# Three-layer, three-hop graph convolution network with a final layer norm

A Trainium2 kernel in raw Bass, and a series of changes to it. Each change is traced through the code, then its result is given.

The kernel turns the edge list into a dense count matrix A8. The vector engine writes one-hot tiles OB and OK in a ring of three (`onehots`), the tensor engine multiplies them into groups of five column blocks in two alternating PSUM banks (`build`), and the scalar engine copies each group into fp8 (`columns`). Each of three layers then runs projections and hops k = 3, 2, 1, 0 over 25 row tiles, with features and weights held as a high and a low fp16 part; a P item handles an accumulator and a V item writes the next hop's operand. Hop (0, 2) runs while A8 is still being built, and `trailing` fixes how the scalar and the vector engine place the group items ("B") between P and V. Counting semaphores order the engines: s_ob (one-hots ready), s_vis (group built), s_ev (group copied), s_ps, s_a1 and s_d1 (accumulator steps), s_a2 and s_v (V parts). A final verdict sets a flag that sends all engines to a general path when the input leaves the safe range.

## The inputs

The reference program's inputs, by name, type and shape:

~~~text
x: float32 [3125, 256]
src: int32 [50000]
dst: int32 [50000]
edge_type_8: int32 [50000]
L0_gnn_W1: float32 [4, 256, 256]
L0_gnn_b1: float32 [256]
L0_gnn_W2: float32 [4, 256, 256]
L0_gnn_b2: float32 [256]
L0_gnn_W3: float32 [4, 256, 256]
L0_gnn_b3: float32 [256]
~~~

## The kernel

This version passes the check below. Parts that the changes do not touch are left out, as marked.

~~~python
from contextlib import ExitStack
import concourse.bass as bass
from concourse import mybir
P = 128
N = 3125
E = 50000
F = 256
NT = 25
NP = NT * P
TAIL = N - (NT - 1) * P
GD = 4
GS = 5
GW = GS * GD
NW = -(-N // GD)
NG = -(-NW // GS)
NQ = 3
QW = 7
JW = QW * P
HP = 125
HN = N // HP
CHUNK = ((0, 2), (2, 4), (4, 7))
KEYS = NT * GD
WIN = 128
GRAN = 16
BV = 8
NB = -(-NW // BV)
NO = 3
CST = 14
WQ, WT, WP = 3, 10, 15
AHEAD = 4
AQ = (0, 1, 2, 3)
AL = (3, 8, 12, 16, 20, 23)
FAR = 10000.0
RB = 4
SC = 2048.0
SV = 16.0
EPS = 1e-5
HALF = 64
XL = 2 * NT + 16
NCH = -(-E // P)
PT = 9
LOW = 2.0 ** -10
HIGH = 60000.0
AMAX = 87.5
NAM = 4 * NT
ALU = mybir.AluOpType
ACT = mybir.ActivationFunctionType
AX = mybir.AxisListType
F32 = mybir.dt.float32
F16 = mybir.dt.float16
F8 = mybir.dt.float8e4
I32 = mybir.dt.int32
I16 = mybir.dt.int16
U8 = mybir.dt.uint8
def rows(t):
    return P if t < NT - 1 else TAIL
def schedule():
    out = [("T", 0, 0), ("T", 0, 1)]
    for t in range(NT):
        if t + 2 < NT:
            out.append(("T", 0, t + 2))
        out.append(("P", 0, 3, t))
    for L in range(3):
        for k in (2, 1, 0):
            for t in range(NT):
                out.append(("P", L, k, t))
                if k == 0 and L < 2:
                    if t >= 1:
                        out.append(("T", L + 1, t - 1))
                    if t >= 2:
                        out.append(("P", L + 1, 3, t - 2))
        if L < 2:
            out.append(("P", L + 1, 3, NT - 2))
# ... lines 74 to 76 left out
def general_path(nc, x, edges, Ws, bb, vd, out, A8, bank, cst, dg, w, g, lnb, identf, onesf, S, s_msg):
# ... lines 78 to 80 left out
    def take(n, dt=F32):
        v = region[:, at[0]:at[0] + 4 * n].bitcast(dt)
        at[0] += 4 * n
        return v
# ... lines 85 to 97 left out
    def op(name, fn, inc=1):
        line.append((name, fn, inc))
    def loop(fns, lp):
        line.append(("loop", fns, lp))
    def opened(e):
        e.sem_inc(S["s_ld"], 1)
        e.sem_inc(S["s_turn"], 1)
# ... lines 105 to 115 left out
    DG = bank[7]
    op("pe", lambda e: e.matmul(DG[:, 0:NT], oh[:, 0:P], oh[:, 0:NT], start=True, stop=False, skip_group_check=True))
    loops = [0]
    def deg_dve(e, i, n0):
        e.wait_ge(S["s_ld"], i + n0 + 1)
        e.tensor_scalar(oh[:, 0:P], iot[:, 0:P], dlo[:, bass.ds(i, 1)], None, ALU.is_equal)
        e.tensor_scalar(oh[:, P:P + NT], iot[:, 0:NT], dhi[:, bass.ds(i, 1)], None,
                        ALU.is_equal).then_inc(S["s_lp"], 1)
    def deg_pe(e, i, n0):
        e.wait_ge(S["s_lp"], i + n0 + 1)
        e.matmul(DG[:, 0:NT], oh[:, 0:P], oh[:, P:P + NT], start=False, stop=False,
                 skip_group_check=True).then_inc(S["s_ld"], 1)
    loop({"dve": deg_dve, "pe": deg_pe}, 0)
    op("dve", lambda e: e.tensor_copy(dg[:, 0, :], DG[:, 0:NT]))
    op("dve", lambda e: e.tensor_scalar(dg[:, 1, :], dg[:, 0, :], 1.0, None, ALU.max))
    op("act", lambda e: e.activation(dg[:, 2, :], dg[:, 1, :], ACT.Sqrt))
    op("dve", lambda e: e.reciprocal(dg[:, 3, :], dg[:, 1, :]))
    op("dve", lambda e: e.tensor_scalar(dg[:, 4, :], dg[:, 0, :], 1.0, None, ALU.min))
# ... lines 134 to 141 left out
    def turned(t):
        for c in range(2):
            op("pe", lambda e, c=c: e.transpose(bank[6][:, c * P:(c + 1) * P], gt[:, c * P:(c + 1) * P],
                                                identf[:, :]))
        op("dve", lambda e: e.tensor_copy(gTs[:, :, t * P:(t + 1) * P],
                                          bank[6][:, 0:F].rearrange("p (c m) -> p c m", c=2)))
    def project(L, k, t, acc, first):
        for c in range(2):
            op("pe", lambda e, c=c: e.matmul(acc, gTs[:, c, t * P:(t + 1) * P], Wf[:, c, k, :],
                                             start=(first and c == 0), stop=False, skip_group_check=True))
    def v_out(t, acc, b):
        op("dve", lambda e: e.tensor_scalar(wt, acc, cst[:, 0, t:t + 1], None, ALU.mult))
        op("sp", lambda e: e.dma_start(vd[b][t * P:(t + 1) * P, :], wt), 16)
# ... lines 155 to 159 left out
    for L in range(3):
# ... lines 161 to 167 left out
        for k in (2, 1, 0):
            for q in range(NQ):
# ... lines 170 to 174 left out
                loops[0] += 1
                def hop_dve(e, i, n0, q=q):
                    e.wait_ge(S["s_ld"], i + n0 + 1)
                    e.tensor_copy(smi[:, 0:1], srcI[:, bass.ds(i, 1)])
                    e.tensor_scalar(sm[:, 0:1], dstF[:, bass.ds(i, 1)], float(-q * PT * P), None,
                                    ALU.add).then_inc(S["s_lp"], 1)
                    e.wait_ge(S["s_lp"], 2 * i + n0 + n0 - NCH + 1)
                    e.tensor_scalar(oh, iot, sm[:, 0:1], None, ALU.is_equal).then_inc(S["s_lp"], 1)
                def hop_pool(e, i, n0, ms=s_msg[loops[0] - 1], src=vd[(k + 1) % 2 if k < 2 else 1]):
                    e.wait_ge(S["s_lp"], 2 * i + n0 + n0 - NCH + 1)
                    e.sem_inc(S["s_pl"], 1)
                    e.indirect_dma_start(msg, None, src[:, :],
                                         bass.IndirectOffsetOnAxis(ap=smi[:, 0:1], axis=0)).then_inc(ms, 16)
                def hop_pe(e, i, n0, ms=s_msg[loops[0] - 1], tiles=tiles, accs=accs):
                    e.wait_ge(S["s_lp"], 2 * i + n0 + n0 - NCH + 2)
                    e.wait_ge(ms, i * 16 + 16)
                    for n, t in enumerate(tiles):
                        mm = e.matmul(accs[t], oh[:, n * P:(n + 1) * P], msg, start=False, stop=False,
                                      skip_group_check=True)
                    mm.then_inc(S["s_ld"], 1)
                loop({"dve": hop_dve, "pool": hop_pool, "pe": hop_pe}, loops[0])
                for t in tiles:
# ... lines 197 to 214 left out
                    op("dve", lambda e: e.tensor_scalar(ln[:, 7:8], ln[:, 7:8], EPS, None, ALU.add))
                    op("act", lambda e: e.activation(ln[:, 8:9], ln[:, 7:8], ACT.Sqrt))
                    op("dve", lambda e: e.reciprocal(ln[:, 9:10], ln[:, 8:9]))
                    op("dve", lambda e: e.scalar_tensor_tensor(ln[:, 10:11], ln[:, 9:10], ln[:, 7:8], ln[:, 8:9],
# ... lines 219 to 247 left out
def groups_of(t):
    last = [-1] + [min(NG - 1, (P * (i + 1) - 1) // GW) for i in range(NT)]
    return list(range(last[t] + 1, last[t + 1] + 1)) if t < NT else []
def trailing(sched, empty, split):
    out = []
    held = None
    for it in sched:
        if it[0] == "T":
            out.append(it)
            continue
        L, k, t = it[1:]
        if k == 2 and held:
            out.append(held)
            held = None
        if (L, k) == (0, 2):
            gs = [("B", gi) for gi in groups_of(t + 1)]
            before = ("P", 0, 2, t - 1), ("V", 0, 2, t - 1)
            out += (gs[:empty] + ([before[0]] if t else []) + gs[empty:split] + ([before[1]] if t else [])
                    + gs[split:])
            if t == NT - 1:
                out += [it, ("V",) + it[1:]]
            continue
        out.append(it)
        if held:
            out.append(held)
        held = ("V",) + it[1:] if k > 0 else None
        if held and (L, k) != (0, 3):
            out.append(held)
            held = None
    return out
def bass_tag_gnn_layernorm(nc, x, table, heads, edges, Ws, bs, vd, degd, out):
    SCHED = schedule()
    pe_no, v_no, t_no = {}, {}, {}
    for it in SCHED:
        if it[0] == "T":
            t_no[it[1:]] = len(t_no)
# ... lines 284 to 289 left out
    with ExitStack() as ctx:
        def sb(name, shape, dt):
            return ctx.enter_context(nc.sbuf_tensor(name, shape, dt))
        def ps(name, shape, dt):
            return ctx.enter_context(nc.psum_tensor(name, shape, dt))
        def sem(name):
            return ctx.enter_context(nc.semaphore(name))
        A8 = sb("A8", [P, NT, NP], F8)
        V = [sb(f"V{i}", [P, NT, 512], F16) for i in range(2)]
        AT = sb("AT", [P, NP], F16)
        gT = sb("gT", [P, NT, 2, 2, P], F16)
        Whl = sb("Whl", [P, 3, 2, 4, 512], F16)
        bb = sb("bb", [P, 3, F], F32)
        identf = sb("identf", [P, P], F32)
        stat = sb("stat", [P, 12 * NT + 3], F32)
        ast = sb("ast", [P, NAM], F32)
        ones16 = sb("ones16", [P, 2], F16)
        thS = sb("thS", [P, GD + 1], F32)
        cS = sb("cS", [P, len(AQ), GD + 1], F32)
        cD = sb("cD", [P, len(AQ), GD], F32)
# ... lines 310 to 322 left out
        flag = sb("flag", [1, 2], I32)
        onesf = sb("onesf", [P, 2], F32)
        v1 = V[1][:, :, :].rearrange("p a b -> p (a b)")
        Wraw = v1[:, 0:4096].bitcast(F32).rearrange("p (m n) -> p m n", m=8)
        Wsc = v1[:, 4096:8192].bitcast(F32).rearrange("p (m n) -> p m n", m=8)
        w12 = Whl[:, 1:3, :, :, :].rearrange("p l c k n -> p (l c k n)")
        OB = w12[:, 0:NO * P * BV].rearrange("p (r j v) -> p r j v", r=NO, v=BV)
        OK = w12[:, 3072:3072 + NO * KEYS * BV].rearrange("p (r j v) -> p r j v", r=NO, v=BV)
        iotaB = w12[:, 5472:5472 + P * BV].rearrange("p (j v) -> p j v", v=BV)
        KKb = w12[:, 6496:6496 + NB * BV]
        KBb = w12[:, 7280:7280 + NB * BV]
        v0 = V[0][:, :, :].rearrange("p a b -> p (a b)")
        g1 = gT[:, :, :, :, :].rearrange("p a b c d -> p (a b c d)")
        LT = ([v0[:, i * JW:(i + 1) * JW] for i in range(14)] + [g1[:, i * JW:(i + 1) * JW] for i in range(10)]
              + [AT[:, 0:JW]])
        iotaJ = AT[:, JW:2 * JW]
        G = g1[:, 8960:8960 + 4 * JW].bitcast(I32).rearrange("p (q s e) -> p q s e", q=QW, s=2)
# ... lines 340 to 356 left out
        PB = [bank[bank_of[e]] for e in range(len(p_of))]
        TB = bank[3:5]
        BB = bank[5:7]
        names = ("s_h s_w s_b s_cst s_cnt s_idx s_gat s_wk s_ki s_kt s_kb s_ka s_lt s_la s_hs s_vis s_ev s_ob s_dw s_dr s_dz s_dt s_wq s_wi s_deg s_dg s_sq s_cs "
                 "s_whi s_wp s_x s_ps s_a1 s_d1 s_a2 s_v s_gx s_g s_tp s_th s_tl s_z s_ln s_sd s_o s_dd s_st s_ck s_pk s_flag s_turn s_lp s_ld s_pl s_at s_sg s_dl").split()
        S = {n: sem(n) for n in names}
        t2 = w[:, 2:4, :]
# ... lines 364 to 367 left out
        block = ctx.enter_context(nc.Block())
        general = general_path(nc, x, edges, Ws, bb, vd, out, A8, bank, cst, dg, w, g, lnb, identf, onesf, S, s_msg)
        def ending(eng, name):
            eng.wait_ge(S["s_flag"], 1)
            bad = eng.value_load(flag[0:1, 0:1], min_val=0, max_val=1)
            with eng.If(bad != 0):
                general(eng, name)
        @block.sync
        def _(sp):
            def store(t):
                sp.wait_ge(S["s_o"], t + 1)
                sp.dma_start(out[t * P:t * P + rows(t), :], g[0:rows(t), t % RB, :]).then_inc(s_ol[t % RB], 16)
            sp.dma_start(hI, heads.rearrange("(p i) -> p i", i=HN)).then_inc(S["s_h"], 16)
            for c in range(2):
                sp.dma_start(Wraw[:, 4 * c:4 * c + 4, :], Ws[0][:, c * P:(c + 1) * P, :].rearrange("k f n -> f k n"))\
                  .then_inc(S["s_w"], 16)
            for i in range(RB):
                sp.dma_start(xr[:, i, :], x[i * P:(i + 1) * P, :]).then_inc(s_xl[i], 16)
            for L in range(3):
                sp.dma_start(bb[:, L, :], bs[L].rearrange("(a n) -> a n", a=1).broadcast_to([P, F])).then_inc(S["s_b"], 16)
            sp.wait_ge(S["s_dw"], 2)
            sp.dma_start(degd.rearrange("(q p w) -> p q w", q=QW, w=GD), dgw[:, :, :]).then_inc(S["s_dr"], 16)
            sp.wait_ge(S["s_dr"], 16)
            sp.dma_start(dgT[:, :], degd[0:NP].rearrange("(a b) -> a b", b=P)).then_inc(S["s_dt"], 16)
            for i in range(RB, XL):
                if i < NT + RB:
                    sp.wait_ge(S["s_gx"], i - RB + 1)
                elif i < NT + 16 + RB:
                    sp.wait_ge(S["s_wq"], 3 * (i - RB - NT) + 3)
                else:
                    sp.wait_ge(S["s_z"], i - RB - NT - 16 + 1)
                if NT <= i < NT + 16:
                    L, c, k = 1 + (i - NT) // 8, (i - NT) // 4 % 2, (i - NT) % 4
                    sp.dma_start(xr[:, i % RB, :], Ws[L][k, c * P:(c + 1) * P, :]).then_inc(s_xl[i % RB], 16)
                    continue
                t = i if i < NT else i - NT - 16
                sp.dma_start(xr[0:rows(t), i % RB, :], x[t * P:t * P + rows(t), :]).then_inc(s_xl[i % RB], 16)
                if i - NT - 16 - RB >= 0:
                    store(i - NT - 16 - RB)
            for t in range(NT - RB, NT):
                store(t)
            for i in range(RB):
                sp.wait_ge(s_ol[i], 16 * len(range(i, NT, RB)))
            ending(sp, "sp")
        @block.gpsimd
        def _(pool):
            iota = dict(channel_multiplier=0, allow_small_or_imprecise_dtypes=True)
            pool.memset(ones16[:, 0:1], 1.0).then_inc(S["s_cst"], 1)
            pool.iota(iotaJ, pattern=[[1, JW]], base=0, **iota).then_inc(S["s_cst"], 1)
            pool.memset(ones16[:, 1:2], 0.5).then_inc(S["s_cst"], 1)
            pool.iota(thr[:, 0, :], pattern=[[GD * P, QW]], base=0, channel_multiplier=GD,
                      allow_small_or_imprecise_dtypes=True).then_inc(S["s_cst"], 1)
            pool.wait_ge(S["s_cst"], 4)
            pool.tensor_scalar(thr[:, 1, :], thr[:, 0, :], 1.5, 0.0, ALU.add, ALU.add).then_inc(S["s_cst"], 1)
            pool.iota(thS[:, :], pattern=[[-2, GD + 1]], base=GD, **iota).then_inc(S["s_cst"], 1)
            pool.memset(identf[:, :], 0.0).then_inc(S["s_cst"], 1)
            pool.wait_ge(S["s_cst"], 7)
            pool.affine_select(out=identf[:, :], in_=identf[:, :], compare_op=ALU.not_equal, fill=1.0, base=0,
                               pattern=[[-1, P]], channel_multiplier=1).then_inc(S["s_cst"], 1)
            pool.iota(iotaB, pattern=[[1, P], [0, BV]], base=0, **iota).then_inc(S["s_cst"], 1)
            pool.memset(want[:, 0:1], float(E)).then_inc(S["s_cst"], 1)
            pool.memset(want[:, 1:2], 0.0).then_inc(S["s_cst"], 1)
            pool.memset(want[:, 2:3], 15.0).then_inc(S["s_cst"], 1)
            pool.memset(onesf[:, :], 1.0).then_inc(S["s_cst"], 1)
            pool.memset(A8[:, :, (NG - 1) * GW:NP], 0.0).then_inc(S["s_cst"], 1)
            pool.wait_ge(S["s_idx"], 1)
            for c, (q0, q1) in enumerate(CHUNK):
                for q in range(q0, q1):
                    pool.indirect_dma_start(G[:, q, :, :].rearrange("p s e -> p (s e)"), None, table[:, :],
                                            bass.IndirectOffsetOnAxis(ap=idx[:, q:q + 1], axis=0)).then_inc(s_gl[c], 16)
            pool.wait_ge(S["s_w"], 32)
            hl = Whl[:, 0].rearrange("p c k n -> p (c k) n")
            pool.tensor_scalar(Wsc, Wraw, SV * SC, None, ALU.mult).then_inc(S["s_wp"], 1)
            pool.wait_ge(S["s_whi"], 1)
            pool.wait_ge(S["s_wp"], 1)
            pool.tensor_scalar(Wraw, hl[:, :, 0:F], SC, None, ALU.mult).then_inc(S["s_wp"], 1)
            pool.wait_ge(S["s_wp"], 2)
            pool.tensor_tensor(hl[:, :, F:512], Wsc, Wraw, ALU.subtract).then_inc(S["s_wp"], 1)
            pool.wait_ge(S["s_cs"], 1)
            for t in range(NT):
                pool.wait_ge(s_xl[t % RB], 16 * (t // RB + 1))
                if t >= RB:
                    pool.wait_ge(S["s_tp"], t - RB + 1)
                pool.tensor_scalar(g[:, t % RB, :], xr[:, t % RB, :], cst[:, 2, t:t + 1], 0.0, ALU.mult,
                                   ALU.add).then_inc(S["s_gx"], 1)
            for t in range(NT):
                pool.wait_ge(S["s_ev"], groups_of(t)[-1] + 1)
                src = A8[0:HALF, NT - 1, t * P:(t + 1) * P]
                pool.tensor_copy(AT[0:HALF, t * P:(t + 1) * P], src).then_inc(S["s_at"], 1)
                pool.wait_ge(S["s_at"], 2 * t + 1)
                pool.tensor_scalar(AT[HALF:P, t * P:(t + 1) * P], AT[0:HALF, t * P:(t + 1) * P], 1.0 / SC, 0.0, ALU.mult,
                                   ALU.add).then_inc(S["s_at"], 1)
            for i in range(16):
                L, c, k = 1 + i // 8, i // 4 % 2, i % 4
                raw = xr[:, (NT + i) % RB, :]
                pool.wait_ge(S["s_wi"], i + 1)
                pool.tensor_scalar(raw, raw, SV, 0.0, ALU.mult, ALU.add).then_inc(S["s_wq"], 1)
                pool.wait_ge(S["s_wq"], 3 * i + 1)
                pool.tensor_tensor(raw, raw, Whl[:, L, c, k, 0:F], ALU.subtract).then_inc(S["s_wq"], 1)
                pool.wait_ge(S["s_wq"], 3 * i + 2)
                pool.tensor_scalar(Whl[:, L, c, k, F:512], raw, SC, 0.0, ALU.mult, ALU.add).then_inc(S["s_wq"], 1)
            ending(pool, "pool")
        @block.scalar
        def _(act):
            act.wait_ge(S["s_cst"], 1)
            act.activation(lnb[:, 0, 0:1], ones16[:, 0:1], ACT.Sign)
            act.wait_ge(S["s_cst"], 2)
            act.wait_ge(S["s_hs"], 2)
            for i in AL:
                act.activation(LT[i][0:HP, :], iotaJ[0:HP, :], ACT.Sign, bias=hb[:, i:i + 1]).then_inc(S["s_la"], 1)
            act.wait_ge(S["s_w"], 32)
            act.activation(Whl[:, 0].rearrange("p c k n -> p (c k) n")[:, :, 0:F], Wraw, ACT.Copy,
                           scale=SV).then_inc(S["s_whi"], 1)
            act.wait_ge(S["s_cst"], CST)
            for c, (q0, q1) in enumerate(CHUNK):
                n0, n1 = q0 * P, min(q1 * P, NB * BV)
                act.wait_ge(S["s_dl"], c + 1)
                for q in [q for q in AQ if q0 <= q < q1]:
                    for i in range(GD + 1):
                        n = (q * (GD + 1) + i) * P
                        act.activation(v0[:, n:n + P], gf[:, q * P:(q + 1) * P], ACT.Sign, scale=2.0,
                                       bias=thS[:, i:i + 1], accum_out=cS[:, q, i:i + 1]).then_inc(S["s_sg"], 1)
                act.wait_ge(S["s_kt"], c + 1)
                act.activation(KBb[:, n0:n1], TB[1][:, 0:n1 - n0], ACT.Copy).then_inc(S["s_ka"], 1)
            act.activation(thS[:, 0:2], onesf[:, :], ACT.Sqrt)
            def columns(gi):
                n = min(GS, NW - gi * GS)
                act.wait_ge(S["s_vis"], gi + 1)
                act.activation(A8[:, :, gi * GW:gi * GW + n * GD].rearrange("p a (g w) -> p a g w", w=GD),
                               BB[gi % 2][:, 0:n * KEYS].rearrange("p (g a w) -> p a g w", a=NT, w=GD),
                               ACT.Copy, saturate=False).then_inc(S["s_ev"], 1)
            for gi in groups_of(0):
                columns(gi)
            act.wait_ge(S["s_dg"], 2)
            act.activation(dg[:, 2, :], dg[:, 1, :], ACT.Sqrt).then_inc(S["s_sq"], 1)
            act.wait_ge(S["s_cs"], 1)
            for it in trailing(SCHED, 0, 2):
                if it[0] == "B":
                    columns(it[1])
                    continue
                if it[0] == "T":
                    _, L, t = it
                    j = t_no[(L, t)]
                    act.wait_ge(S["s_tp"], j + 1)
                    act.activation(gT[:, t, :, 0, :], TB[j % 2][:, 0:F].rearrange("p (c m) -> p c m", c=2),
                                   ACT.Copy, scale=1.0 / SC).then_inc(S["s_th"], 1)
                    continue
                what, L, k, t = it
                e = pe_no[(L, k, t)]
                if what == "V":
                    v = v_no[(L, k, t)]
                    act.wait_ge(S["s_d1"], e + 1)
                    r = P if t < NT - 1 else HALF
                    act.activation(V[vbuf[(L, k)]][0:r, t, 0:F], PB[e][0:r, 0:F], ACT.Copy,
                                   scale=1.0 / SC).then_inc(S["s_a2"], 1)
                    if (L, k) == (0, 1) and t < 16:
                        i = NT + t
                        act.wait_ge(s_xl[i % RB], 16 * (i // RB + 1))
                        act.wait_ge(S["s_vis"], NG)
                        act.activation(Whl[:, 1 + t // 8, t // 4 % 2, t % 4, 0:F], xr[:, i % RB, :], ACT.Copy,
                                       scale=SV).then_inc(S["s_wi"], 1)
                    continue
                act.wait_ge(S["s_ps"], e + 1)
                if e >= RB:
                    act.wait_ge(S["s_d1"], e - RB + 1)
                lo = PB[e][:, F:512]
                if k > 0:
                    sc = cst[:, 0, t:t + 1]
                elif L < 2:
                    sc = 1.0 / SV
                else:
                    sc = cst[:, 4, t:t + 1]
                act.activation(t1[:, e % RB, :], lo, ACT.Copy, scale=sc).then_inc(S["s_a1"], 1)
                if k == 0 and L == 2:
                    act.wait_ge(S["s_ln"], t + 1)
                    act.activation(lnb[:, t % RB, 8:9], lnb[:, t % RB, 7:8], ACT.Sqrt).then_inc(S["s_sd"], 1)
            ending(act, "act")
        @block.tensor
        def _(pe):
            pe.wait_ge(S["s_cst"], 3)
            def emptied(was):
                if was[1] > 0:
                    pe.wait_ge(S["s_v"], v_no[was] + 1)
                else:
                    pe.wait_ge(S["s_d1"], pe_no[was] + 1)
            def build(gi):
                if gi == len(groups_of(0)):
                    emptied(p_of[last_init])
                if gi >= 2:
                    pe.wait_ge(S["s_ev"], gi - 1)
                for k in range(min(GS, NW - gi * GS)):
                    vis = GS * gi + k
                    b = vis // BV
                    if k == 0 or vis % BV == 0:
                        pe.wait_ge(S["s_ob"], 2 * b + 2)
                    mm = pe.matmul(BB[gi % 2][:, k * KEYS:(k + 1) * KEYS], OB[:, b % NO, :, vis % BV],
                                   OK[:, b % NO, :, vis % BV], start=(k == 0), stop=True, skip_group_check=True)
                mm.then_inc(S["s_vis"], 1)
            for i in range(HN):
                on_act = sum(a <= i for a in AL)
                if i in AL:
                    pe.wait_ge(S["s_la"], on_act)
                else:
                    pe.wait_ge(S["s_lt"], i + 1 - on_act)
                for q in range(QW):
                    mm = pe.matmul(bank[7][:, q:q + 1], LT[i][0:HP, q * P:(q + 1) * P], ones16[0:HP, int(i in AL):int(i in AL) + 1],
                                   start=(i == 0 and q == 0), stop=(i == HN - 1), skip_group_check=True)
            mm.then_inc(S["s_cnt"], 1)
            pe.wait_ge(S["s_cst"], CST)
            for c, (q0, q1) in enumerate(CHUNK):
                pe.wait_ge(S["s_ki"], c + 1)
                pe.wait_ge(S["s_kb"], c)
                pe.wait_ge(S["s_ka"], c)
                for m in range(2):
                    for q in range(q1 - q0):
                        src = tf[:, 384 * m + q * P:384 * m + (q + 1) * P]
                        mm = pe.transpose(TB[m][:, q * P:(q + 1) * P], src, identf[:, :])
                mm.then_inc(S["s_kt"], 1)
            for gi in groups_of(0):
                build(gi)
            pe.wait_ge(S["s_dt"], 16)
            pe.transpose(bank[7][:, 0:NT], dgT[:, :], identf[0:NT, 0:NT]).then_inc(S["s_deg"], 1)
            pe.wait_ge(S["s_wp"], 3)
            def work(it, within={}):
                if it[0] == "T":
# ... lines 593 to 600 left out
                    for c in range(2):
                        mm = pe.transpose(TB[j % 2][:, c * P:(c + 1) * P], g[:, j % RB, c * P:(c + 1) * P],
                                          identf[:, :])
                    mm.then_inc(S["s_tp"], 1)
# ... lines 605 to 618 left out
                for c in range(2):
                    pe.matmul(acc[:, :], gT[:, t, c, 0, :], Whl[:, L, c, k, :], start=(c == 0), stop=False,
                              skip_group_check=True)
                    mm = pe.matmul(acc[:, F:512], gT[:, t, c, 1, :], Whl[:, L, c, k, 0:F], start=False,
                                   stop=(k == 3 and c == 1), skip_group_check=True)
                if k < 3:
# ... lines 625 to 650 left out
                if (L, k, t) == (2, 0, 18):
                    pe.wait_ge(S["s_ck"], 2)
                    pe.matmul(bank[7][0:1, 128:130], onesf[:, 0:1], chk[:, 15:17], start=True, stop=True)
                    pe.matmul(bank[7][0:1, 130:131], onesf[0:15, 0:1], chk[0:15, 21:22], start=True,
                              stop=True).then_inc(S["s_pk"], 1)
            within = {}
            for it in SCHED:
                k, t = (3, it[2]) if it[0] == "T" else it[2:]
                if k == 3 and it[1] == 0 and t >= AHEAD + 2 * (it[0] == "T"):
                    within.setdefault(t - AHEAD - 2 * (it[0] == "T"), []).append(it)
                elif it[1] > 0 and (t == NT - 1 and k == 3 or k == 3 and t == NT - 2 and it[0] == "P"):
                    within.setdefault(WT if it[0] == "T" else WP if t == NT - 1 else WQ, []).append(it)
                elif (k, t) == (2, 0):
                    work(it, within)
# ... lines 665 to 669 left out
        def _(dve):
            dve.wait_ge(S["s_h"], 16)
            dve.tensor_scalar(hs, hI, 1.0 / GD, None, ALU.mult).then_inc(S["s_hs"], 1)
            dve.wait_ge(S["s_hs"], 1)
            dve.wait_ge(S["s_cst"], 2)
            dve.tensor_scalar(hb, hs, -1.0, -0.125, ALU.mult, ALU.add).then_inc(S["s_hs"], 1)
            for i in range(HN):
# ... lines 677 to 682 left out
            def link(ins):
                nonlocal kk
                kk += 1
                ins.then_inc(S["s_wk"], 1)
                dve.wait_ge(S["s_wk"], kk)
            dve.wait_ge(S["s_cst"], CST)
            junk = 0
            for c, (q0, q1) in enumerate(CHUNK):
                dve.wait_ge(s_gl[c], 16 * (q1 - q0))
                n = q1 - q0
                def part(ap, at):
                    return ap[:, at:at + n * P].rearrange("p (q e) -> p q e", q=n)
# ... lines 695 to 711 left out
                if c:
                    dve.wait_ge(S["s_kt"], c)
                link(dve.tensor_copy(part(tf, 384), bi))
                link(dve.tensor_tensor(sq, dl, dl, ALU.mult))
                link(dve.scalar_tensor_tensor(kf, ai, float(GD), dl, ALU.mult, ALU.add))
                link(dve.tensor_scalar(sq, sq, 2.5, FAR, ALU.is_gt, ALU.mult))
                dve.tensor_tensor(part(tf, 0), kf, sq, ALU.add).then_inc(S["s_ki"], 1)
                n0, n1 = q0 * P, min(q1 * P, NB * BV)
                dve.wait_ge(S["s_kt"], c + 1)
                dve.tensor_scalar(KKb[:, n0:n1], TB[0][:, 0:n1 - n0], 1.5, None, ALU.add).then_inc(S["s_kb"], 1)
            nb = 0
            def onehots(gi):
                nonlocal nb
                while nb < NB and BV * nb <= GS * (gi + 1) - 1:
                    if nb == 0:
                        dve.wait_ge(S["s_kb"], len(CHUNK))
                        dve.wait_ge(S["s_ka"], len(CHUNK))
                    if nb >= NO:
                        dve.wait_ge(S["s_vis"], (BV * (nb - NO) + BV - 1) // GS + 1)
                    at = slice(BV * nb, BV * (nb + 1))
                    dve.tensor_tensor(OB[:, nb % NO, :, :], iotaB, KBb[:, at].unsqueeze(1).broadcast_to([P, P, BV]),
                                      ALU.is_equal).then_inc(S["s_ob"], 1)
                    dve.tensor_tensor(OK[:, nb % NO, :, :], iotaB[:, 0:KEYS, :],
                                      KKb[:, at].unsqueeze(1).broadcast_to([P, KEYS, BV]),
                                      ALU.is_equal).then_inc(S["s_ob"], 1)
                    nb += 1
# ... lines 738 to 740 left out
            def dl_(ins):
                nonlocal nd
                nd += 1
                ins.then_inc(S["s_dd"], 1)
                dve.wait_ge(S["s_dd"], nd)
# ... lines 746 to 753 left out
            dl_(dve.tensor_scalar(cst[:, 1, :], cst[:, 0, :], SC, None, ALU.mult))
            dve.wait_ge(S["s_sq"], 1)
            dl_(dve.reciprocal(dg[:, 5, :], dg[:, 2, :]))
            dl_(dve.tensor_tensor(dg[:, 6, :], dg[:, 5, :], dg[:, 1, :], ALU.mult))
            dl_(dve.tensor_tensor(dg[:, 7, :], dg[:, 6, :], dg[:, 2, :], ALU.add))
            dl_(dve.tensor_scalar(cst[:, 2, :], dg[:, 7, :], 0.5 * SC, None, ALU.mult))
            dl_(dve.reciprocal(dg[:, 5, :], dg[:, 7, :]))
            dl_(dve.tensor_scalar(cst[:, 3, :], dg[:, 5, :], 2.0 / SV, None, ALU.mult))
            dve.tensor_scalar(cst[:, 4, :], dg[:, 5, :], 2.0 / (SV * SC), None, ALU.mult).then_inc(S["s_cs"], 1)
            onehots(len(groups_of(0)) + 2)
            dve.wait_ge(S["s_cs"], 1)
            dve.wait_ge(S["s_b"], 48)
            nst = nam = 0
            def largest(col, ap, axis):
                nonlocal nst
                dve.tensor_reduce(stat[:, col:col + 1], ap, axis, ALU.max,
                                  apply_absolute_value=True).then_inc(S["s_st"], 1)
                nst += 1
            def verdict(part):
                if part == 0:
                    verdict_maxima()
                elif part == 1:
                    verdict_ranges()
                else:
                    dve.wait_ge(S["s_pk"], 2)
                    dl_(dve.tensor_copy(chk[0:1, 24:27], bank[7][0:1, 128:131]))
                    dl_(dve.tensor_tensor(chk[0:1, 28:31], chk[0:1, 24:27], want[:, 0:3], ALU.not_equal))
                    dve.tensor_reduce(flag[:, 0:1], chk[0:1, 28:31], AX.X, ALU.max).then_inc(S["s_flag"], 1)
            def verdict_maxima():
                assert nam == NAM
                dve.wait_ge(S["s_st"], nst)
                dl_(dve.tensor_reduce(chk[:, 0:12], stat[:, 0:12 * NT].rearrange("p (m t) -> p m t", t=NT), AX.X,
                                      ALU.max))
                dl_(dve.tensor_copy(chk[:, 12:15], stat[:, 12 * NT:12 * NT + 3]))
                dl_(dve.tensor_reduce(chk[:, 15:16], dg[:, 0, :], AX.X, ALU.add))
                dl_(dve.tensor_reduce(chk[:, 17:18], ast[:, :], AX.X, ALU.max))
                dve.tensor_scalar(chk[:, 16:17], chk[:, 17:18], AMAX, None, ALU.is_ge).then_inc(S["s_ck"], 1)
            def verdict_ranges():
                dve.wait_ge(S["s_pk"], 1)
                dl_(dve.tensor_reduce(chk[0:15, 18:19], bank[7][0:15, 0:P], AX.X, ALU.max))
                dl_(dve.tensor_scalar(chk[0:15, 19:20], chk[0:15, 18:19], LOW, None, ALU.is_ge))
                dl_(dve.tensor_scalar(chk[0:15, 20:21], chk[0:15, 18:19], HIGH, None, ALU.is_le))
                dve.tensor_tensor(chk[0:15, 21:22], chk[0:15, 19:20], chk[0:15, 20:21],
                                  ALU.mult).then_inc(S["s_ck"], 1)
            for it in trailing(SCHED, 3, 4):
                if it[0] == "B":
                    onehots(it[1])
                    continue
                if it[0] == "T":
                    _, L, t = it
                    j = t_no[(L, t)]
                    dve.wait_ge(S["s_th"], j + 1)
                    dve.scalar_tensor_tensor(gT[:, t, :, 1, :], gT[:, t, :, 0, :], -SC,
                                             TB[j % 2][:, 0:F].rearrange("p (c m) -> p c m", c=2),
                                             ALU.mult, ALU.add).then_inc(S["s_tl"], 1)
                    if L:
                        largest(9 * NT + j, gT[:, t, :, 0, :], AX.XY)
                    continue
                what, L, k, t = it
                e = pe_no[(L, k, t)]
                hi = PB[e][:, 0:F]
                we = w[:, t % 2, :]
                if k > 0:
                    v = v_no[(L, k, t)]
                    vb = V[vbuf[(L, k)]]
                if what == "V":
                    dve.wait_ge(S["s_a2"], v + 1)
                    if t < NT - 1:
                        lo, r = vb[:, t, F:512], P
                    else:
                        lo, r = vb[HALF:P, t, 0:F], HALF
                    dve.scalar_tensor_tensor(lo, vb[0:r, t, 0:F], -SC, hi[0:r, :], ALU.mult,
                                             ALU.add).then_inc(S["s_v"], 1)
                    if (L, k) not in ((0, 3), (0, 2)):
                        if t == NT - 1:
                            dve.wait_ge(S["s_v"], v + 1)
                        largest(v, vb[:, t, 0:F], AX.X)
                    if (L, k) == (0, 1):
                        largest(9 * NT + t, gT[:, t, :, 0, :], AX.XY)
                        largest(v_no[(0, 2, t)], V[vbuf[(0, 2)]][:, t, 0:F], AX.X)
                    if (L, k) == (1, 1) and t < 3:
                        largest(12 * NT + t, Whl[:, t].rearrange("p c k n -> p (c k) n")[:, :, 0:F], AX.XY)
                    if k < 3 and L > 0 and nam < NAM:
                        a_, i_ = nam // 4, nam % 4
                        dve.tensor_reduce(ast[:, nam:nam + 1], A8[:, a_, 800 * i_:800 * i_ + 800].bitcast(U8), AX.X,
                                          ALU.max).then_inc(S["s_st"], 1)
                        nam += 1
                        nst += 1
                    continue
# ... lines 843 to 848 left out
                elif L < 2:
                    j = t_no[(L + 1, t)]
                    dve.wait_ge(S["s_a1"], e + 1)
                    dl_(dve.scalar_tensor_tensor(t2[:, t % 2, :], bb[:, L, :], cst[:, 2, t:t + 1],
                                                 t1[:, e % RB, :], ALU.mult, ALU.add))
                    dve.scalar_tensor_tensor(we, hi, SC / SV, t2[:, t % 2, :], ALU.mult,
                                             ALU.add).then_inc(S["s_d1"], 1)
                    dve.wait_ge(S["s_d1"], e + 1)
# ... lines 857 to 885 left out
def kernel(**inputs):
# ... lines 887 to 905 left out
    ap = {k: nc.dram_tensor("in_" + k, v.shape, _mybir.dt.from_np(v.dtype), kind="ExternalInput").ap()
          for k, v in arrays.items()}
    out = nc.dram_tensor("out_0", (N, F), _mybir.dt.float32, kind="ExternalOutput").ap()
    degd = nc.dram_tensor("degd", (JW * GD,), _mybir.dt.float32, kind="Internal").ap()
    vd = [nc.dram_tensor(f"vd{i}", (NP, F), _mybir.dt.float32, kind="Internal").ap() for i in range(2)]
# ... lines 911 to 915 left out
~~~

## The check

Each version is built for the chip and then run in the instruction-level simulator with its race detector on. The run must end, and the outputs must be finite and agree with the reference within bounds. A version can fail by a data race (a PSUM bank conflict among them), a semaphore race, a deadlock, NaN or inf, wrong values, a read of memory that it has not written, or a refusal by the build. The simulator fills memory that was never written with NaN and refuses most reads of bytes that still belong to an earlier tile.

## Change 1, to the kernel above

~~~diff
--- before.py
+++ after.py
@@ -487,9 +487,10 @@
                         n = (q * (GD + 1) + i) * P
                         act.activation(v0[:, n:n + P], gf[:, q * P:(q + 1) * P], ACT.Sign, scale=2.0,
                                        bias=thS[:, i:i + 1], accum_out=cS[:, q, i:i + 1]).then_inc(S["s_sg"], 1)
-                act.wait_ge(S["s_kt"], c + 1)
-                act.activation(KBb[:, n0:n1], TB[1][:, 0:n1 - n0], ACT.Copy).then_inc(S["s_ka"], 1)
-            act.activation(thS[:, 0:2], onesf[:, :], ACT.Sqrt)
+            act.wait_ge(S["s_w"], 32)
+            act.activation(Whl[:, 0].rearrange("p c k n -> p (c k) n")[:, :, 0:F], Wraw, ACT.Copy,
+                           scale=SV).then_inc(S["s_whi"], 1)
+            act.wait_ge(S["s_cst"], CST)
             def columns(gi):
                 n = min(GS, NW - gi * GS)
                 act.wait_ge(S["s_vis"], gi + 1)
@@ -501,7 +502,7 @@
             act.wait_ge(S["s_dg"], 2)
             act.activation(dg[:, 2, :], dg[:, 1, :], ACT.Sqrt).then_inc(S["s_sq"], 1)
             act.wait_ge(S["s_cs"], 1)
-            for it in trailing(SCHED, 0, 2):
+            for it in trailing(SCHED, 1, 3):
                 if it[0] == "B":
                     columns(it[1])
                     continue
@@ -544,7 +545,7 @@
             ending(act, "act")
         @block.tensor
         def _(pe):
-            pe.wait_ge(S["s_cst"], 3)
+            pe.wait_ge(S["s_cst"], 2)
             def emptied(was):
                 if was[1] > 0:
                     pe.wait_ge(S["s_v"], v_no[was] + 1)
~~~

On the scalar engine the change replaces the KBb copy and its s_ka increment, and the Sqrt on thS, by a second Whl activation after the chunk loop, and it calls trailing(SCHED, 1, 3); the tensor engine first waits for s_cst at 2. Two things are to be checked: whether every s_ka wait still has enough increments, and whether ones16[:, 1:2] is written before the count matmuls read it.

The waits `pe.wait_ge(S["s_ka"], c)` ask for 0, 1 and 2, and `onehots` asks for `len(CHUNK)`, which is 3. The removed KBb activation is the line that incremented s_ka, so the count stays 0 and the tensor engine's wait at c = 1 is never met. That fault stands behind the count matmuls in the tensor engine's program, so the matmuls come first.

`pool.memset(ones16[:, 1:2], 0.5)` is the third increment of s_cst, behind the memset of column 0 and the iota of iotaJ. With `pe.wait_ge(S["s_cst"], 2)` the tensor engine goes on after the first two. Trips i = 0, 1, 2 read column 0. Trip i = 3 is the first in AL: it waits for s_la at 1 and reads column 1.

The scalar engine raises s_la after s_cst 2 and s_hs 2; the vector engine raises s_hs after s_h 16 and s_cst 2. No wait on this path counts the third increment, so the matmul's read is unordered against the write of the same bytes: a data race.

Verdict: it fails with a data race.

Result: the version failed with a data race.

~~~text
RaceCondition: Single-core race (core 0)
READ(ones16) without proper synchronization with prior op WRITE(ones16) which is Pool instruction #8, but this READ is only synchronized with Pool instructions through #7.
Prior Instruction I-880 :  PL Memset out=[dt.float16@ones16_set+1:[[2, 128], [1, 1]]] mode=Const constant=14336  update:S[s_cst]++1
Current Instruction I-3714 :  PE Matmult wait:S[s_la]>=1 out=[dt.float32@pb7_set:[[512, 128], [1, 1]]] in=[dt.float16@ones16_set+1:[[2, 125], [1, 1]], dt.float16@V0_set+2688:[[12800, 125], [1, 128]]] start_tensor_calc=False stop_tensor_calc=False tile_size=(128, 128) tile_position=(0, 0) 
~~~

## Change 2, to the kernel above

~~~diff
--- before.py
+++ after.py
@@ -26,7 +26,7 @@
 NB = -(-NW // BV)
 NO = 3
 CST = 14
-WQ, WT, WP = 3, 10, 15
+WQ, WT, WP = 3, 12, 17
 AHEAD = 4
 AQ = (0, 1, 2, 3)
 AL = (3, 8, 12, 16, 20, 23)
@@ -795,7 +795,7 @@
                 dl_(dve.tensor_scalar(chk[0:15, 20:21], chk[0:15, 18:19], HIGH, None, ALU.is_le))
                 dve.tensor_tensor(chk[0:15, 21:22], chk[0:15, 19:20], chk[0:15, 20:21],
                                   ALU.mult).then_inc(S["s_ck"], 1)
-            for it in trailing(SCHED, 3, 4):
+            for it in trailing(SCHED, 3, 5):
                 if it[0] == "B":
                     onehots(it[1])
                     continue
~~~

The change raises WT and WP to 12 and 17, and the vector engine's trailing split from 4 to 5. Two things are to be checked: whether the s_vis wait in onehots for the group moved ahead of V is met by builds that do not need that V's s_v, and whether work(it, within) issues the deferred T and P before the (2, 0) hop needs their V tile.

Let a be the first group of `groups_of(t + 1)`. The vector engine now issues onehots(a) to (a + 2), P of tile t - 1, onehots(a + 3) and (a + 4), then V of that tile. In `onehots(gi)`, 8 * nb is at most 5 * gi + 4, so the s_vis wait is at most gi - 2. The moved group waits for at most a + 2, which is build(a + 1). On the scalar engine `trailing(SCHED, 0, 2)` puts columns(a + 1), with the same s_vis count, ahead of V, and the vector engine's V waits for that V's s_a2. The passing kernel therefore reaches build(a + 1) with that s_v still missing, and the order of these builds is unchanged.

For layer 0, `t - AHEAD - 2 * (it[0] == "T")` gives tile 24 the keys 20 for P and 18 for T, and its (2, 0) hop gets its V tile in time. WP and WT act only where `it[1] > 0`. There 17 and 12 lie below 20 and 18, T still precedes P, and tile 23 keeps key 3. The V tile is issued before its use.

Verdict: it passes the check.

Result: the version passed the check.

## Change 3, on top of change 2

~~~diff
--- before.py
+++ after.py
@@ -26,7 +26,7 @@
 NB = -(-NW // BV)
 NO = 3
 CST = 14
-WQ, WT, WP = 3, 12, 17
+WQ, WT, WP = 3, 10, 15
 AHEAD = 4
 AQ = (0, 1, 2, 3)
 AL = (3, 8, 12, 16, 20, 23)
~~~

The change returns WT and WP to 10 and 15 and keeps the vector engine's trailing(SCHED, 3, 5). Two things are to be checked: whether onehots for the fifth group, ahead of V, waits on s_vis only for builds that do not need that V's s_v, and whether the T and P placed by within find their s_gx, s_tl and accumulator waits satisfiable at the earlier positions.

Let a be the first group of `groups_of(t + 1)`. With (3, 5) the fifth group, onehots(a + 4), stands between P and V of tile t - 1. From 8 * nb <= 5 * gi + 4 its s_vis wait is at most a + 2, which is build(a + 1). At t = 1, a is 13: onehots(17) reaches nb = 11 and waits for 71 // 5 + 1 = 15, which is build(14). The scalar engine runs P, columns(13), columns(14), V, and columns(14) waits for the same 15. The vector engine's V waits for the s_a2 that this V raises, so in the version it starts from V already needs build(14). That build is reached without V's s_v.

WT and WP key items only under `it[1] > 0`, so s_gx, which Pool raises 25 times for layer 0, is complete by then. `trailing` uses empty and split only at `(L, k) == (0, 2)`, so the items of later layers keep their order on the scalar and vector engines. With 10 and 15 the tensor engine's program is that of the passing kernel above: T at 10 feeds P at 15, and s_tl and the accumulator waits meet the same increments.

Verdict: it passes the check.

Result: the version passed the check.

## Change 4, to the kernel above

~~~diff
--- before.py
+++ after.py
@@ -795,7 +795,7 @@
                 dl_(dve.tensor_scalar(chk[0:15, 20:21], chk[0:15, 18:19], HIGH, None, ALU.is_le))
                 dve.tensor_tensor(chk[0:15, 21:22], chk[0:15, 19:20], chk[0:15, 20:21],
                                   ALU.mult).then_inc(S["s_ck"], 1)
-            for it in trailing(SCHED, 3, 4):
+            for it in trailing(SCHED, 2, 5):
                 if it[0] == "B":
                     onehots(it[1])
                     continue
~~~

The change calls the vector engine's trailing with (2, 5) instead of (3, 4), so two groups of onehots precede P and three lie between P and V. Two things are to be checked: whether each s_ob count that build awaits is reached without a P or V that depends on that build, and whether the s_vis waits between P and V are met without that V's s_v.

Let a be the first group of `groups_of(t + 1)`. The vector engine now issues onehots(a), (a + 1), P of tile t - 1, onehots(a + 2) to (a + 4), then V. The group that moved behind P is a + 2. build(a + 2) waits for s_ev at a + 1, from columns(a); on the scalar engine columns(a) follows P, which waits for that tile's s_ps. The kernel above passes, so the tensor engine raises that s_ps ahead of build(a + 2), and P does not need onehots(a + 2). The scalar engine's V stands behind columns(a + 1), hence behind build(a + 1). Its one-hots are issued ahead of P, so V needs no group placed after it.

Between P and V the last group is a + 4. With 8 * nb <= 5 * gi + 4 an s_vis wait is at most gi - 2, here a + 2, which is build(a + 1). columns(a + 1) waits for the same count ahead of the scalar engine's V, and the vector engine's V needs that V's s_a2. The passing kernel thus reaches build(a + 1) without this tile's s_v, and every wait between P and V is met.

Verdict: it passes the check.

Result: the version passed the check.
